# A change to a kernel

A Trainium2 kernel in raw Bass. Each change is traced through the code before it is run; then its result is given, and at the end why.

## The inputs

From the reference program:

~~~python
kernel_name = 'mk_decoder_preln_d2_seqx_r8_ae4f0e'
~~~

The reference program's inputs, by name, type and shape:

~~~text
x: float32 [8, 256, 128]
ctx_1024: float32 [8, 256, 128]
L0_attn_W_q: float32 [128, 128]
L0_attn_W_k: float32 [128, 128]
L0_attn_W_v: float32 [128, 128]
L0_attn_W_o: float32 [128, 128]
L0_xattn_Wq: float32 [128, 128]
L0_xattn_bq: float32 [128]
L0_xattn_Wk: float32 [32, 128]
L0_xattn_bk: float32 [32]
L0_xattn_Wv: float32 [32, 128]
L0_xattn_bv: float32 [32]
L0_xattn_Wo: float32 [128, 128]
L0_xattn_bo: float32 [128]
L0_ffn_W_in: float32 [2040, 128]
L0_ffn_b_in: float32 [2040]
L0_ffn_W_out: float32 [128, 2040]
L1_attn_Wq: float32 [128, 128]
L1_attn_bq: float32 [128]
L1_attn_Wk: float32 [128, 128]
L1_attn_bk: float32 [128]
L1_attn_Wv: float32 [128, 128]
L1_attn_bv: float32 [128]
L1_attn_Wo: float32 [128, 128]
L1_attn_bo: float32 [128]
L1_xattn_Wq: float32 [128, 128]
L1_xattn_bq: float32 [128]
L1_xattn_Wk: float32 [128, 128]
L1_xattn_bk: float32 [128]
L1_xattn_Wv: float32 [128, 128]
L1_xattn_bv: float32 [128]
L1_xattn_We: float32 [128, 256]
L1_xattn_be: float32 [128]
L1_ffn_mosa_router_w: float32 [128, 8]
L1_ffn_mosa_wqkv: float32 [128, 8, 192]
L1_ffn_mosa_wo: float32 [512, 128]
L1_ffn_dense_wqkv: float32 [128, 8, 192]
L1_ffn_dense_wo: float32 [512, 128]
~~~

## The kernel

This version passes the check below. Parts that the changes do not touch are left out, as marked.

~~~python
from contextlib import ExitStack
import numpy as np
import concourse.bass as bass
from concourse import mybir
ALU = mybir.AluOpType
ACT = mybir.ActivationFunctionType
AX_X = mybir.AxisListType.X
F32 = mybir.dt.float32
BF16 = mybir.dt.bfloat16
I32 = mybir.dt.int32
ds = bass.ds
P = 128
B = 8
T = 256
TILES = B * T // P
H = 16
DH = P // H
UNITS = B * H
BPAIRS = B // 2
TAIL = 4
SLOTS = 4
ROUNDS = UNITS // SLOTS
COLS = P // SLOTS
# ... lines 24 to 28 left out
class Sems:
# ... lines 30 to 35 left out
    def clear(self):
        numbers = sorted(s.num for s in self.made.values())
        first = 0
        for i in range(1, len(numbers) + 1):
            if i == len(numbers) or numbers[i] != numbers[i - 1] + 1:
                self.nc.gpsimd.sem_clear(range(numbers[first], numbers[i - 1] + 1))
                first = i
# ... lines 43 to 51 left out
    def step(ins):
        n[0] += 1
        ins.then_inc(chain, 1)
        v.wait_ge(chain, n[0])
# ... lines 56 to 69 left out
def before(i):
    return i + 1
def after(i):
    return i + 2
# ... lines 74 to 82 left out
def prepare_heads(nc, stage, X, ctx_dram, consts, tensors, drams, topk):
    ident = consts["ident"]
    qs, ks, vaug, w, bias, bo, parts = tensors
    w_dram, b_dram, bo_dram, rope_dram = drams
    with ExitStack() as ctx:
        def sb(name, shape, dt=F32):
            return ctx.enter_context(nc.sbuf_tensor(f"{stage}_{name}", shape, dt))
        def bank(name):
            return ctx.enter_context(nc.psum_tensor(f"{stage}_{name}", [P, 2, T], F32))
        sem = Sems(nc, ctx, stage + "p")
# ... lines 93 to 113 left out
        credited = xT_done + xnT_made + v_done + v_made + r_made + d1_made + xn_made + qk_done + part0_made + part1_made + part2_made
# ... lines 115 to 119 left out
        with nc.Block() as block:
# ... lines 121 to 152 left out
            def _(v):
# ... lines 154 to 166 left out
                def rotate_chunk(i, more):
                    if more:
                        normalise_chunk(i + 1)
                    for par in range(2):
# ... lines 171 to 176 left out
                        else:
                            for s in range(2):
                                v.scalar_tensor_tensor(r[:, par, s, :], A[:, s, :], bias[:, 2 * s:2 * s + 1], rope[:, s, :],
                                                       ALU.add, ALU.mult).then_inc(chain, 1)
                                v.scalar_tensor_tensor(r2[:, par, s, :], C[:, s, :], bias[:, 2 * s + 1:2 * s + 2],
                                                       rope[:, 2 + s, :], ALU.add, ALU.mult).then_inc(chain, 1)
                            v.wait_ge(chain, 4)
                            v.sem_clear(chain)
                            v.tensor_tensor(r[:, par], r[:, par], r2[:, par], ALU.add).then_inc(r_made[par], 1)
# ... lines 186 to 188 left out
            def _(act):
# ... lines 190 to 196 left out
                def copy_chunk(i, more):
                    for par in range(2):
                        act.wait_ge(v_done[par], after(i))
                        act.copy(by_batch(vaug)[:, :, ds(i, 1), :, par, 0:DH].rearrange("p k c h d -> p k (c h) d"),
                                 pV[par].rearrange("p k (h d) -> p k h d", d=DH)).then_inc(v_made[par], 1)
# ... lines 202 to 204 left out
                        act.copy(parts[:, ds(i, 1), 0, :, par], r[:, par].unsqueeze(1)).then_inc(part0_made[par], 1)
                    for par in range(2):
                        act.wait_ge(d1_made[par], after(i))
                        act.copy(parts[:, ds(i, 1), 1, :, par], d1[:, par].unsqueeze(1)).then_inc(part1_made[par], 1)
# ... lines 209 to 214 left out
            def _(pe):
# ... lines 216 to 222 left out
                def project_chunk(i, more):
                    for par in range(2):
# ... lines 225 to 227 left out
                        for s in range(2):
                            ins = pe.matmul(pA[par][:, s, :], w[:, 2 * s, :], src[s][:, par, :], start=True, stop=True)
                            if not topk:
# ... lines 231 to 242 left out
def attend_heads(nc, stage, X, consts, tensors, topk, attentions_before):
    ident, ones = consts["ident"], consts["ones"]
    qs, ks, vaug, w, bias, bo, parts = tensors
    with ExitStack() as ctx:
        def sb(name, shape, dt=F32):
            return ctx.enter_context(nc.sbuf_tensor(f"{stage}_{name}", shape, dt))
        def bank(name):
            return ctx.enter_context(nc.psum_tensor(f"{stage}_{name}", [P, 2, T], F32))
        sem = Sems(nc, ctx, stage + "a")
        m8 = sb("m8", [P, SLOTS, 2, 4, 8]) if topk else None
        nmax = sb("nmax", [P, SLOTS, 2])
# ... lines 254 to 303 stand in the diff
            def _(sp):
                for i in range(BPAIRS // 2, BPAIRS):
                    for part in range(3):
                        stack_part(sp, i, part, tensors, consts["stacked"][1])
                sp.wait_ge(consts["stacked"][1], half)
            @block.gpsimd
            def _(pool):
                for s in credited:
                    pool.sem_inc(s, 1)
                pool.memset(vslot[:], 0.0).then_inc(sem("vslot_cleared"), 1)
# ... lines 314 to 320 stand in the diff
                            pool.wait_ge(topk_done[j], after(i))
                            pool.wait_ge(exp_done[j], before(i))
                            pool.sem_inc(sem("waited_pool"), 1)
                            pool.tensor_scalar(nmax[:, j, :], m8[:, j, :, 0, 0], -1.0, 0.0, ALU.mult, ALU.add)\
                                .then_inc(nmax_made[j], 1)
                            pool.wait_ge(exp_done[j], after(i))
                            pool.tensor_tensor(prob[:, j], prob[:, j], prest[:, j % 2], ALU.subtract).then_inc(p_made[j], 1)
# ... lines 328 to 334 stand in the diff
                    n = 0
                    for rnd in range(TOPK // 8):
                        src = pS[j] if rnd == 0 else rest[:, j]
                        for qt in range(2):
                            if rnd:
# ... lines 340 to 342 left out
                        for qt in range(2):
                            v.wait_ge(chain, n - 1)
                            ins = v.match_replace(rest[:, j, qt, :], m8[:, j, qt, rnd, :], src[:, qt, :], LOW)
                            if n < 4 * TOPK // 8 - 1:
                                ins.then_inc(chain, 1)
                            else:
                                ins.then_inc(topk_done[j], 1)
# ... lines 350 to 381 stand in the diff
                with v.Fori(0, B // TAIL) as i:
                    for j in range(TAIL):
                        units = oall[:, ds(i * (TAIL * H) + j // 2 * 2 * H + j % 2, H, step=2), :, :].rearrange("p h q d -> p q h d")
                        v.wait_ge(oT_done[j], before(i))
                        v.reciprocal(rsum[:, j], units[:, :, :, DH]).then_inc(tail, 1)
                        v.wait_ge(tail, 1)
                        v.sem_clear(tail)
                        v.tensor_tensor(on[:, j], units[:, :, :, 0:DH],
                                        rsum[:, j].unsqueeze(3).broadcast_to([P, 2, H, DH]), ALU.mult).then_inc(norm_done[j], 1)
                    for j in range(TAIL):
                        tiles = X[:, ds(i * (2 * TAIL) + j * 2, 2), :]
                        v.wait_ge(y_done[j], after(i))
# ... lines 394 to 437 stand in the diff
                        act.wait_ge(oT_done[j], after(i))
                        act.wait_ge(y_done[j], before(i))
# ... lines 440 to 493 stand in the diff
                        pe.wait_ge(norm_done[j], after(i))
                        pe.wait_ge(onT_made[j], before(i))
                        for qt in range(2):
                            ins = pe.transpose(pOT[j][:, qt * P:(qt + 1) * P],
                                               on[:, j, qt].rearrange("p h d -> p (h d)"), ident[:])
                        ins.then_inc(oT_done[j], 1)
                    for j in range(TAIL):
                        pe.wait_ge(onT_made[j], after(i))
                        pe.wait_ge(x_done[j], before(i))
                        for qt in range(2):
                            pe.matmul(pY[j][:, qt, :], onT[:, j, qt * P:(qt + 1) * P], w[:, 5, :], start=True, stop=False)
                            ins = pe.matmul(pY[j][:, qt, :], ones[0:1, :], bo[:], start=False, stop=True)
                        ins.then_inc(y_done[j], 1)
        sem.clear()
def head_attention(nc, stage, X, ctx_dram, consts, drams, topk, attentions_before):
    with ExitStack() as ctx:
        def sb(name, shape, dt=F32):
            return ctx.enter_context(nc.sbuf_tensor(f"{stage}_{name}", shape, dt))
        tensors = (
            consts["qs"],
            consts["ks"],
            sb("vaug", [P, 2, UNITS, DH + 1]),
# ... lines 516 to 518 left out
            sb("parts", [P, BPAIRS, 3, 2, 2, T], BF16),
        )
        prepare_heads(nc, stage, X, ctx_dram, consts, tensors, drams, topk)
        attend_heads(nc, stage, X, consts, tensors, topk, attentions_before)
DEPTH = 7
# ... lines 524 to 529 stand in the diff
          slice(level(7).start + 512, WIDTH)]
NCHUNK = -(-WIDTH // P)
def tree_ffn(nc, stage, X, consts, drams):
    ident = consts["ident"]
    win_dram, bin_dram, wout_dram = drams
    with ExitStack() as ctx:
        def sb(name, shape, dt=F32):
            return ctx.enter_context(nc.sbuf_tensor(f"{stage}_{name}", shape, dt))
        def bank(name):
            return ctx.enter_context(nc.psum_tensor(f"{stage}_{name}", [P, 512], F32))
        sem = Sems(nc, ctx, stage)
# ... lines 541 to 544 left out
        win = sb("win", [P, WIDTH])
        wout = sb("wout", [P, NCHUNK, P])
        b3 = consts["qs"][0:3].rearrange("p u n -> p (u n)")[:, 0:WIDTH]
        ones3 = sb("ones3", [3, P], BF16)
        xn = sb("xn", [P, 2, P])
        xnT = sb("xnT", [P, 2, P])
# ... lines 551 to 558 stand in the diff
        pY = bank("pY")
        def pair(name):
            return [sem(f"{name}{i}") for i in range(2)]
        xn_made, xT_done, xnT_made, y_done, x_done = (pair(n) for n in ("xn_made", "xT_done", "xnT_made", "y_done", "x_done"))
        logits, silu_made, decided, masked, aT_done, aT_made = (
            [pair(f"{n}{c}_") for c in range(4)] for n in ("logits", "silu", "decided", "masked", "aT_done", "aT_made"))
        credited = xn_made + xT_done + xnT_made + y_done + x_done + sum(
            logits + silu_made + decided[:2] + masked + aT_done + aT_made, [])
        def tiles(eng, step, finish):
            step(0, 0, None, 1)
            step(0, 1, 0, 0)
            with eng.Fori(1, TILES // 2) as i:
                step(i, 0, i - 1, 1)
                step(i, 1, i, 0)
            finish(TILES // 2 - 1, 1)
        def chunk_groups(g):
            return range(4 * g, 4 * g + 4)
        def rows(k):
            return min(P, WIDTH - k * P)
        with nc.Block() as block:
# ... lines 579 to 591 stand in the diff
                for s in credited:
                    pool.sem_inc(s, 1)
                pool.memset(ones3[:], 1.0).then_inc(sem("ones3_made"), 1)
# ... lines 595 to 607 stand in the diff
                chain = sem("path_chain")
                def start(i, par):
                    v.wait_ge(xT_done[par], before(i))
                    v.tensor_scalar(xn[:, par], X[:, ds(i * 2 + par, 1), :], mean[:, ds(i * 2 + par, 1)],
                                    rstd[:, ds(i * 2 + par, 1)], ALU.subtract, ALU.mult).then_inc(xn_made[par], 1)
                def end(i, par):
                    n = 0
                    for d in range(DEPTH):
# ... lines 616 to 627 left out
                        v.tensor_tensor(path[:, par, up.start:mid], path[:, par, lv], path[:, par, mid:up.stop],
                                        ALU.subtract).then_inc(chain, 1)
                        n += 1
                        if d >= DEPTH - 2:
                            v.wait_ge(chain, n)
                            v.sem_inc(decided[c][par], 1)
                    v.sem_clear(chain)
                    for c in range(4):
# ... lines 636 to 641 stand in the diff
                def step(i, par, before_i, before_par):
# ... lines 643 to 650 stand in the diff
                    act.wait_ge(xT_done[par], after(i))
                    act.wait_ge(logits[3][par], before(i))
                    act.copy(xnT[:, par], pX[:, 0:P]).then_inc(xnT_made[par], 1)
                    for c in range(4):
# ... lines 655 to 658 left out
                        act.activation(acts[:, par, CHUNKS[c]], pL[c][:, 0:size], ACT.Silu).then_inc(silu_made[c][par], 1)
                def end(i, par):
                    for g in range(4):
                        act.wait_ge(aT_done[g][par], after(i))
                        if g == 0:
                            act.wait_ge(y_done[par], before(i))
                        for k in chunk_groups(g)[-1:]:
                            n = rows(k)
                        if n == P:
                            ins = act.copy(actsT[:, par, 4 * g:4 * g + 4, :].rearrange("p k n -> p (k n)"), pT[g % 2][:])
                        else:
                            act.copy(actsT[:, par, 4 * g:4 * g + 3, :].rearrange("p k n -> p (k n)"), pT[g % 2][:, 0:3 * P])
                            ins = act.copy(actsT[0:n, par, 4 * g + 3, :], pT[g % 2][0:n, 3 * P:4 * P])
                        ins.then_inc(aT_made[g][par], 1)
                def step(i, par, before_i, before_par):
                    start(i, par)
                    if before_i is not None:
                        end(before_i, before_par)
                tiles(act, step, end)
            @block.tensor
            def _(pe):
                pe.wait_ge(sem("w_in"), 48)
                pe.wait_ge(sem("b3_in"), 48)
                pe.wait_ge(sem("ones3_made"), 1)
                def start(i, par, before_i, before_par):
# ... lines 684 to 686 left out
                    pe.transpose(pX[:, 0:P], xn[:, par], ident[:]).then_inc(xT_done[par], 1)
                    pe.wait_ge(xnT_made[par], after(i))
                    for c in range(4):
# ... lines 690 to 693 left out
                        pe.matmul(pL[c][:, 0:size], ones3[:], b3[:, CHUNKS[c]], start=False, stop=True).then_inc(logits[c][par], 1)
                def end(i, par):
# ... lines 696 to 705 left out
                    pe.wait_ge(x_done[1 - par], after(i - 1) if par == 0 else after(i))
# ... lines 707 to 711 left out
                    ins.then_inc(y_done[par], 1)
                def step(i, par, before_i, before_par):
                    start(i, par, before_i, before_par)
                    if before_i is not None:
                        end(before_i, before_par)
                tiles(pe, step, end)
        sem.clear()
def entangled_attention(nc, stage, X, ctx_dram, consts, drams):
    ident, ones = consts["ident"], consts["ones"]
    w_dram, b_dram, bvrow_dram = drams
    with ExitStack() as ctx:
        def sb(name, shape, dt=F32):
            return ctx.enter_context(nc.sbuf_tensor(f"{stage}_{name}", shape, dt))
        def bank(name):
            return ctx.enter_context(nc.psum_tensor(f"{stage}_{name}", [P, 2, T], F32))
        sem = Sems(nc, ctx, stage)
# ... lines 728 to 740 left out
        vaug = sb("vaug", [P, 2, 2, P + 1])
        entT = sb("entT", [P, 2, T])
        nmax = sb("nmax", [P, 2, 2])
        prob = sb("prob", [P, 2, 2, T])
        probT = sb("probT", [P, 2, 2, T])
        rsum = sb("rsum", [P, 2, 2])
        pX, pQK, pVT, pV, pE, pS, pPT, pO = (bank(n) for n in ("pX", "pQK", "pVT", "pV", "pE", "pS", "pPT", "pO"))
# ... lines 748 to 764 left out
        with nc.Block() as block:
# ... lines 766 to 777 left out
            def _(v):
# ... lines 779 to 795 left out
                def end(i, par):
# ... lines 797 to 813 left out
            def _(act):
# ... lines 815 to 825 left out
                def end(i, par):
                    act.wait_ge(nmax_made[par], after(i))
                    act.wait_ge(t_done[par], before(i))
                    for qt in range(2):
                        ins = act.activation(prob[:, par, qt, :], pS[:, qt, :], ACT.Exp, bias=nmax[:, par, qt:qt + 1])
                    ins.then_inc(exp_done[par], 1)
# ... lines 832 to 835 left out
            def _(pe):
# ... lines 837 to 860 left out
                def end(i, par):
# ... lines 862 to 885 left out
HW = 64
K = T // 8
MASKED = -1e30
def route_tokens(nc, stage, X, consts, shared, drams):
    ident = consts["ident"]
    xn_all, xnT_all, slots = shared
    with ExitStack() as ctx:
        def sb(name, shape, dt=F32):
            return ctx.enter_context(nc.sbuf_tensor(f"{stage}r_{name}", shape, dt))
        def bank(name):
            return ctx.enter_context(nc.psum_tensor(f"{stage}r_{name}", [P, 2, T], F32))
        sem = Sems(nc, ctx, stage + "r")
        ROWS = NH * B
# ... lines 899 to 905 left out
        scores = sb("scores", [ROWS, T])
# ... lines 907 to 948 left out
                def step(ins):
                    n[0] += 1
                    ins.then_inc(chain, 1)
                    v.wait_ge(chain, n[0])
# ... lines 953 to 1000 left out
def dense_heads(nc, stage, X, consts, shared, drams):
    ident = consts["ident"]
    xn_all, xnT_all, slots = shared
    HP = NH // 2
    with ExitStack() as ctx:
        def sb(name, shape, dt=F32):
            return ctx.enter_context(nc.sbuf_tensor(f"{stage}d_{name}", shape, dt))
        def bank(name, shape=(P, 2, T)):
            return ctx.enter_context(nc.psum_tensor(f"{stage}d_{name}", list(shape), F32))
        sem = Sems(nc, ctx, stage + "d")
# ... lines 1011 to 1013 left out
        identb = sb("identb", [P, P], BF16)
        causal = sb("causal", [P, P], BF16)
# ... lines 1016 to 1018 left out
        vaug = sb("vaug", [P, 2, 2, 2, HW + 1])
        nmax = sb("nmax", [P, 2, 2, 2])
        prob = sb("prob", [P, 2, 2, 2, T])
        probT = sb("probT", [P, 2, 3, P])
        rsum = sb("rsum", [P, 2, 2, 2])
        on = sb("on", [P, 2, HP, 2, HW])
        onT = sb("onT", [P, 2, HP, P])
        pA, pC, pV, pPT, pO, pM = (bank(n) for n in ("pA", "pC", "pV", "pPT", "pO", "pM"))
        pS = bank("pS", (P, 2, 2, T))
# ... lines 1028 to 1034 left out
        t_done, probT_made = (t0_done, t1_done), (probT0_made, probT1_made)
        batch_names = ("xb_made", "oT0_done", "oT1_done", "onT0_made", "onT1_made", "y_done", "x_done")
        bmade = {n: sem(n) for n in batch_names}
        xb_made, oT0_done, oT1_done, onT0_made, onT1_made, y_done, x_done = (bmade[n] for n in batch_names)
        BLOCKS = ((0, 0), (0, 1), (1, 1))
        def near(b, hp):
            b, hp = b + hp // HP, hp % HP
            return b, hp, b * 2 + hp // 2, hp % 2
# ... lines 1043 to 1055 left out
        with nc.Block() as block:
# ... lines 1057 to 1083 left out
            def _(v):
# ... lines 1085 to 1091 left out
                def maxima(b, hp, i, par):
                    v.wait_ge(s_done[par], after(i))
                    v.wait_ge(exp_done[par], before(i))
                    v.tensor_reduce(nmax[:, par, 0, :], pS[:, :, 0, 0:P], AX_X, ALU.max, negate=True)
                    v.tensor_reduce(nmax[:, par, 1, :], pS[:, :, 1, :], AX_X, ALU.max, negate=True).then_inc(nmax_made[par], 1)
                def evacuate(b, hp, i, par):
                    _, _, li, lp = near(b, hp - 1)
                    v.wait_ge(t_done[1][par], after(i))
                    v.wait_ge(o_done[lp], after(li))
                    v.tensor_copy(probT[:, 1], flatPT).then_inc(probT_made[1][par], 1)
# ... lines 1102 to 1113 left out
                def add(b):
                    v.wait_ge(y_done, after(b))
                    v.tensor_tensor(X[:, ds(b * 2, 2), :], X[:, ds(b * 2, 2), :], pM[:, :, 0:P], ALU.add).then_inc(x_done, 1)
                def step(b, hp, first, last):
                    if follows(b) and hp == 2:
                        lift(b - 1)
                    maxima(*near(b, hp))
                    if not last:
                        tables(*near(b, hp + 1))
                    if not first:
                        evacuate(*near(b, hp - 1))
                        normalise(*near(b, hp - 1))
                    if follows(b) and hp == 3:
                        add(b - 1)
                def finish(b):
                    evacuate(*near(b, -1))
                    normalise(*near(b, -1))
                    lift(b - 1)
                    add(b - 1)
# ... lines 1133 to 1135 left out
            def _(act):
                def place_v(b, hp, i, par):
                    act.wait_ge(v_done[par], after(i))
                    act.wait_ge(o_done[par], before(i))
                    act.copy(vaug[:, par, :, :, 0:HW], pV[:, :, 0:P].rearrange("p k (x d) -> p k x d", x=2)).then_inc(v_made[par], 1)
                def exponentials(b, hp, i, par):
                    act.wait_ge(nmax_made[par], after(i))
                    act.wait_ge(t_done[1][par], before(i))
                    for x in range(2):
                        for qt in range(2):
                            n = (qt + 1) * P
                            ins = act.activation(prob[:, par, x, qt, 0:n], pS[:, x, qt, 0:n], ACT.Exp, bias=nmax[:, par, qt, x:x + 1])
                    ins.then_inc(exp_done[par], 1)
                def evacuate(b, hp, i, par):
                    _, _, li, lp = near(b, hp - 1)
                    act.wait_ge(t_done[0][par], after(i))
                    act.wait_ge(o_done[lp], after(li))
                    act.copy(probT[:, 0], flatPT).then_inc(probT_made[0][par], 1)
                def lift(b):
                    act.wait_ge(oT0_done, after(b))
                    act.wait_ge(y_done, before(b))
                    act.copy(onT[:, 0], pM[:].rearrange("p a (k q) -> p (a k) q", k=2)).then_inc(onT0_made, 1)
                def step(b, hp, first, last):
                    if follows(b) and hp == 1:
                        lift(b - 1)
                    exponentials(*near(b, hp))
                    if not first:
                        evacuate(*near(b, hp - 1))
                    if not last:
                        place_v(*near(b, hp + 1))
                def finish(b):
                    evacuate(*near(b, -1))
                    lift(b - 1)
                place_v(*near(0, 0))
                units(act, step, finish)
            @block.tensor
            def _(pe):
                pe.wait_ge(sem("w_in"), 48)
                pe.wait_ge(sem("mask_made"), 4)
                def project_qk(b, hp, i, par):
                    _, _, li, lp = near(b, hp - 1)
                    pe.wait_ge(r2_made[lp], after(li))
                    for s in range(2):
                        pe.matmul(pA[:, s, :], w[:, 2 * s, hp, :], xnT_all[:, ds(b * T, T)], start=True, stop=True)
                        ins = pe.matmul(pC[:, s, :], w[:, 2 * s + 1, hp, :], xnT_all[:, ds(b * T, T)], start=True, stop=True)
                    ins.then_inc(qk_done[par], 1)
                def project_v(b, hp, i, par):
                    _, _, li, lp = near(b, hp - 1)
                    if hp == 0:
                        pe.wait_ge(xb_made, after(b))
                    pe.wait_ge(v_made[lp], after(li))
                    for kt in range(2):
                        ins = pe.matmul(pV[:, kt, 0:P], xb[:, kt * P:(kt + 1) * P], w[:, 4, hp, :], start=True, stop=True)
                    ins.then_inc(v_done[par], 1)
                def scores(b, hp, i, par):
# ... lines 1191 to 1205 stand in the diff
                        _, _, li, lp = near(b, hp - 1)
                        pe.wait_ge(exp_done[par], after(i))
                        pe.wait_ge(probT_made[1][lp], after(li))
                    else:
                        pe.wait_ge(probT_made[0][par], after(i))
                    for j, (kt, qt) in enumerate(BLOCKS):
                        ins = pe.transpose(flatPT[:, j, :], prob[:, par, x, qt, kt * P:(kt + 1) * P], ident[:])
                    ins.then_inc(t_done[x][par], 1)
                def products(b, hp, i, par):
                    _, _, li, lp = near(b, hp - 1)
                    pe.wait_ge(v_made[par], after(i))
                    pe.wait_ge(on_made[lp], after(li))
                    for x in range(2):
                        pe.wait_ge(probT_made[x][par], after(i))
                        pe.matmul(o[:, 0, x, :], probT[:, x, 0, :], vaug[:, par, 0, x, :], start=True, stop=True)
                        pe.matmul(o[:, 1, x, :], probT[:, x, 1, :], vaug[:, par, 0, x, :], start=True, stop=False)
                        ins = pe.matmul(o[:, 1, x, :], probT[:, x, 2, :], vaug[:, par, 1, x, :], start=False, stop=True)
                    ins.then_inc(o_done[par], 1)
                def turn(b, qt):
                    if qt == 0:
                        pe.wait_ge(on_made[1], b * 2 + 3)
                        pe.wait_ge(x_done, before(b))
# ... lines 1228 to 1233 left out
                def project_out(b):
# ... lines 1235 to 1238 left out
                    ins.then_inc(y_done, 1)
# ... lines 1240 to 1256 left out
                def finish(b):
                    transposes(*near(b, -1), 0)
                    transposes(*near(b, -1), 1)
                    products(*near(b, -1))
                    turn(b - 1, 0)
                    turn(b - 1, 1)
                    project_out(b - 1)
# ... lines 1264 to 1267 left out
def sparse_heads(nc, stage, X, consts, shared, drams):
    ident = consts["ident"]
    xn_all, xnT_all, slots = shared
    with ExitStack() as ctx:
        def sb(name, shape, dt=F32):
            return ctx.enter_context(nc.sbuf_tensor(f"{stage}m_{name}", shape, dt))
        def bank(name):
            return ctx.enter_context(nc.psum_tensor(f"{stage}m_{name}", [P, 2, T], F32))
        sem = Sems(nc, ctx, stage + "m")
# ... lines 1277 to 1280 left out
        identb = sb("identb", [P, P], BF16)
# ... lines 1282 to 1289 left out
        vaug = sb("vaug", [P, 2, HW + 1])
        nmax = sb("nmax", [P, 2])
        prob = sb("prob", [P, 2, P])
        probT = sb("probT", [P, 2, P])
# ... lines 1294 to 1298 left out
        pG, pQ, pQs, pV, pS, pT, pO, pY = (bank(n) for n in ("pG", "pQ", "pQs", "pV", "pS", "pT", "pO", "pY"))
# ... lines 1300 to 1308 left out
        with nc.Block() as block:
# ... lines 1310 to 1368 left out
                    v.tensor_reduce(nmax[:], pS[:, :, 0:P], AX_X, ALU.max, negate=True).then_inc(made["nmax_made"], 1)
# ... lines 1370 to 1372 left out
                    v.tensor_copy(probT[:], pT[:, :, 0:P]).then_inc(made["probT_made"], 1)
# ... lines 1374 to 1385 left out
                    v.tensor_tensor(X[:, ds(b * 2, 2), :], X[:, ds(b * 2, 2), :], pY[:, :, 0:P], ALU.add).then_inc(made["x_done"], 1)
# ... lines 1387 to 1422 left out
            def _(pe):
# ... lines 1424 to 1455 left out
                def project_v(b):
                    pe.wait_ge(made["v_made"], before(b))
                    for n in range(NH):
                        rows = slice(n % 4 * K, n % 4 * K + K)
                        ins = pe.matmul(pV[rows, n // 4, 0:HW], xgT[:, n * K:(n + 1) * K], w[:, n, 4, :], start=True, stop=True,
                                        skip_group_check=True)
                    ins.then_inc(made["v_done"], 1)
                def step(b, more):
# ... lines 1464 to 1494 left out
                    for n in range(NH):
                        rows = slice(n % 4 * K, n % 4 * K + K)
                        ins = pe.matmul(pG[rows, n // 4, 0:P], avT[:, n // 4, rows], wo[:, n, :], start=True, stop=True,
                                        skip_group_check=True)
# ... lines 1499 to 1524 left out
def build(nc, ins, out, stages=(1, 2, 3, 4, 5, 6)):
    with ExitStack() as ctx:
        def sb(name, shape, dt=F32):
            return ctx.enter_context(nc.sbuf_tensor(name, shape, dt))
        X = sb("X", [P, TILES, P])
        ident = sb("ident", [P, P])
        ones = sb("ones", [P, P])
        stack_ctx = ExitStack()
        qs = stack_ctx.enter_context(nc.sbuf_tensor("qs", [P, UNITS, T], BF16))
        ks = stack_ctx.enter_context(nc.sbuf_tensor("ks", [P, UNITS, T], BF16))
# ... lines 1535 to 1592 left out
def lay_out(x):
# ... lines 1594 to 1605 left out
    def rows(q, k, v, swap):
# ... lines 1607 to 1651 left out
    ins = {k: nc.dram_tensor(f"in_{k}", v.shape, mybir.dt.from_np(v.dtype), kind="ExternalInput").ap()
           for k, v in arrays.items()}
# ... lines 1654 to 1657 left out
~~~

## The check

Each version is built for the chip and then run in the instruction-level simulator with its race detector on. The run must end, and the outputs must be finite and agree with the reference within bounds. A version can fail by a data race, a semaphore race, a deadlock, NaN or inf, wrong values, a read of memory that it has not written, or a refusal by the build. The simulator fills memory that was never written with NaN and refuses most reads of bytes that still belong to an earlier tile.

## Change 1, to the kernel above

~~~diff
--- before.py
+++ after.py
@@ -254,50 +254,56 @@
         prob = sb("prob", [P, SLOTS, 2, T])
         rest = sb("rest", [P, SLOTS, 2, T]) if topk else None
         prest = sb("prest", [P, 2, 2, T]) if topk else None
-        probT = sb("probT", [P, SLOTS, 2, T])
+        SETS = 1 if topk else 2
+        probT = [sb(f"probT{c}", [P, SLOTS, 2, T]) for c in range(SETS)]
         vslot = sb("vslot", [P, 2, SLOTS, COLS])
         oT = sb("oT", [P, T])
         oall = parts[:, 0:BPAIRS // 2].rearrange("p c t s a n -> p (c t s a n)").bitcast(F32)[:, 0:UNITS * 2 * (DH + 1)]\
             .rearrange("p (u q d) -> p u q d", q=2, d=DH + 1)
         rsum = sb("rsum", [P, TAIL, 2, H])
         on = prob[:, 0:TAIL, :, 0:P].rearrange("p j q (h d) -> p j q h d", d=DH)
-        onT = probT[:, 0:TAIL, 0, :]
+        onT = probT[0][:, 0:TAIL, 0, :]
         pS = [bank(f"pS{i}") for i in range(SLOTS)]
-        pPT = [bank(f"pPT{i}") for i in range(2)]
-        bankO, bankQ = bank("pO"), bank("pQ")
+        banksPT = [bank(f"pPT{i}") for i in range(3)]
+        pPT, last_use = [banksPT[i] for i in (0, 1, 2, 1)], (4, 2, 4, 2)
+        bankO = bank("pO")
         pO = bankO[:, 0, :]
-        pQ = bankQ[:, :, 0:P]
+        pQ = bankO[:, 1, :].rearrange("p (q c) -> p q c", q=2)
         pOT = [t[:, 0, :] for t in pS]
-        pY = [t[:, :, 0:P] for t in pPT + [bankO, bankQ]]
-        s_done, nmax_made, exp_done, p_made, t_done, probT_made, pv_done, topk_done = (
+        pY = [t[:, :, 0:P] for t in banksPT + [bankO]]
+        s_done, nmax_made, exp_done, p_made, t_done, probT_made, topk_done = (
             [sem(f"{n}{j}") for j in range(SLOTS)]
-            for n in ("s_done", "nmax_made", "exp_done", "p_made", "t_done", "probT_made", "pv_done", "topk_done"))
+            for n in ("s_done", "nmax_made", "exp_done", "p_made", "t_done", "probT_made", "topk_done"))
         v_placed = [sem(f"v_placed{j}") for j in range(SLOTS)]
-        o_lifted, o_turned, o_kept = sem("o_lifted"), sem("o_turned"), sem("o_kept")
+        pv_done, o_lifted, o_turned, o_kept = sem("pv_done"), sem("o_lifted"), sem("o_turned"), sem("o_kept")
         norm_done, oT_done, onT_made, y_done, x_done = (
             [sem(f"{n}{j}") for j in range(TAIL)] for n in ("norm_done", "oT_done", "onT_made", "y_done", "x_done"))
-        credited = (s_done + nmax_made + exp_done + p_made + t_done + probT_made + pv_done + topk_done + v_placed
-                    + [o_lifted, o_turned, o_kept] + norm_done + oT_done + onT_made + y_done + x_done)
+        credited = (s_done + nmax_made + exp_done + p_made + t_done + probT_made + topk_done + v_placed
+                    + [pv_done, o_lifted, o_turned, o_kept] + norm_done + oT_done + onT_made + y_done + x_done)
         dve_evacuates = () if topk else (0, 2)
-        def near(i, j):
-            return i + j // SLOTS, j % SLOTS
+        def near(i, j, c):
+            return i + j // SLOTS, j % SLOTS, (c + j // SLOTS) % SETS
+        def set_free(i):
+            return before(i) if SETS == 1 else i
         def keep(i, copy):
             copy(oall[:, ds(i * SLOTS, SLOTS), :, :].rearrange("p a q d -> p q a d"),
                  pQ.rearrange("p q (a d) -> p q a d", a=SLOTS)[:, :, :, 0:DH + 1]).then_inc(o_kept, 1)
         def rounds(eng, step, finish, pause=None):
             for j in range(SLOTS):
-                step(0, j, True, False)
+                step(0, j, 0, True, False)
+            def middle(k):
+                for c in (1, 0):
+                    for j in range(SLOTS):
+                        step(k * 2 + (1 if c else 2), j, c % SETS, False, False)
             if pause:
-                with eng.Fori(1, ROUNDS // 2 - 1) as i:
-                    for j in range(SLOTS):
-                        step(i, j, False, False)
+                with eng.Fori(0, ROUNDS // 4 - 1) as k:
+                    middle(k)
                 pause()
-            with eng.Fori(ROUNDS // 2 - 1 if pause else 1, ROUNDS - 1) as i:
-                for j in range(SLOTS):
-                    step(i, j, False, False)
+            with eng.Fori(ROUNDS // 4 - 1 if pause else 0, ROUNDS // 2 - 1) as k:
+                middle(k)
             for j in range(SLOTS):
-                step(ROUNDS - 1, j, False, True)
-            finish(ROUNDS - 1)
+                step(ROUNDS - 1, j, 1 % SETS, False, True)
+            finish(ROUNDS - 1, 1 % SETS)
         half = 16 * 2 * len(TERMS) * BPAIRS // 2 * (attentions_before + 1)
         with nc.Block() as block:
             @block.sync
@@ -314,7 +320,7 @@
                 pool.wait_ge(sem("vslot_cleared"), 1)
                 with pool.Fori(0, ROUNDS) as i:
                     for j in range(SLOTS):
-                        pool.wait_ge(pv_done[j], before(i))
+                        pool.wait_ge(pv_done, before(i))
                         pool.tensor_copy(vslot[:, :, j, 0:DH + 1].unsqueeze(2), vaug[:, :, ds(i * SLOTS + j, 1), :])\
                             .then_inc(v_placed[j], 1)
                         if topk:
@@ -328,7 +334,7 @@
             @block.vector
             def _(v):
                 chain = sem("topk_chain")
-                def largest(i, j):
+                def largest(i, j, c):
                     v.wait_ge(s_done[j], after(i))
                     v.wait_ge(exp_done[j], before(i))
                     v.sem_inc(sem("waited_dve"), 1)
@@ -350,32 +356,32 @@
                             n += 1
                     v.wait_ge(chain, 4 * TOPK // 8 - 1)
                     v.sem_clear(chain)
-                def maxima(i, j):
+                def maxima(i, j, c):
                     v.wait_ge(s_done[j], after(i))
                     v.wait_ge(exp_done[j], before(i))
                     v.tensor_reduce(nmax[:, j, :], pS[j][:], AX_X, ALU.max, negate=True).then_inc(nmax_made[j], 1)
-                def evacuate(i, j):
+                def evacuate(i, j, c):
                     if j in dve_evacuates:
                         v.wait_ge(t_done[j], after(i))
-                        v.wait_ge(pv_done[j], before(i))
-                        v.tensor_copy(probT[:, j], pPT[j % 2][:]).then_inc(probT_made[j], 1)
+                        v.wait_ge(pv_done, set_free(i))
+                        v.tensor_copy(probT[c][:, j], pPT[j][:]).then_inc(probT_made[j], 1)
                 search = largest if topk else maxima
-                def step(i, j, first, last):
+                def step(i, j, c, first, last):
                     if not last or j + 2 < SLOTS:
-                        search(*near(i, j + 2))
+                        search(*near(i, j + 2, c))
                     if not first or j > 0:
-                        evacuate(*near(i, j - 1))
+                        evacuate(*near(i, j - 1, c))
                     if not first and j == 3:
                         keep_round(i - 1)
                 def keep_round(i):
                     if not topk:
                         v.wait_ge(o_turned, after(i))
                         keep(i, v.tensor_copy)
-                def finish(i):
-                    evacuate(i, SLOTS - 1)
+                def finish(i, c):
+                    evacuate(i, SLOTS - 1, c)
                     keep_round(i)
-                search(0, 0)
-                search(0, 1)
+                search(0, 0, 0)
+                search(0, 1, 0)
                 rounds(v, step, finish)
                 v.wait_ge(o_kept, after(ROUNDS - 1))
                 tail = sem("tail_chain")
@@ -394,44 +400,44 @@
                         v.tensor_tensor(tiles, tiles, pY[j], ALU.add).then_inc(x_done[j], 1)
             @block.scalar
             def _(act):
-                def exponentials(i, j):
+                def exponentials(i, j, c):
                     act.wait_ge(nmax_made[j], after(i))
                     act.wait_ge(t_done[j], before(i))
                     if topk:
-                        li, lj = near(i, j - 2)
+                        li, lj, _ = near(i, j - 2, c)
                         act.wait_ge(p_made[lj], after(li))
                         for qt in range(2):
                             act.activation(prest[:, j % 2, qt, :], rest[:, j, qt, :], ACT.Exp, bias=nmax[:, j, qt:qt + 1])
                     for qt in range(2):
                         ins = act.activation(prob[:, j, qt, :], pS[j][:, qt, :], ACT.Exp, bias=nmax[:, j, qt:qt + 1])
                     ins.then_inc(exp_done[j], 1)
-                def evacuate(i, j):
+                def evacuate(i, j, c):
                     if j not in dve_evacuates:
                         act.wait_ge(t_done[j], after(i))
-                        act.wait_ge(pv_done[j], before(i))
-                        act.copy(probT[:, j], pPT[j % 2][:]).then_inc(probT_made[j], 1)
+                        act.wait_ge(pv_done, set_free(i))
+                        act.copy(probT[c][:, j], pPT[j][:]).then_inc(probT_made[j], 1)
                 def lift(i):
-                    act.wait_ge(pv_done[SLOTS - 1], after(i))
+                    act.wait_ge(pv_done, after(i))
                     act.wait_ge(o_turned, before(i))
                     act.copy(oT[:], pO).then_inc(o_lifted, 1)
                 def keep_round(i):
                     if topk:
                         act.wait_ge(o_turned, after(i))
                         keep(i, act.copy)
-                def step(i, j, first, last):
+                def step(i, j, c, first, last):
+                    if not last or j + 1 < SLOTS:
+                        exponentials(*near(i, j + 1, c))
                     if not first and j == 2:
                         lift(i - 1)
-                    if not last or j + 1 < SLOTS:
-                        exponentials(*near(i, j + 1))
                     if not first or j > 0:
-                        evacuate(*near(i, j - 1))
+                        evacuate(*near(i, j - 1, c))
                     if not first and j == 3:
                         keep_round(i - 1)
-                def finish(i):
-                    evacuate(i, SLOTS - 1)
+                def finish(i, c):
+                    evacuate(i, SLOTS - 1, c)
                     lift(i)
                     keep_round(i)
-                exponentials(0, 0)
+                exponentials(0, 0, 0)
                 rounds(act, step, finish)
                 with act.Fori(0, B // TAIL) as i:
                     for j in range(TAIL):
@@ -440,54 +446,53 @@
                         act.activation(onT[:, j], pOT[j], ACT.Identity, bias=bias[:, 4:5]).then_inc(onT_made[j], 1)
             @block.tensor
             def _(pe):
-                def scores(i, j):
+                def scores(i, j, c):
                     pe.wait_ge(exp_done[j], before(i))
                     unit = ds(i * SLOTS + j, 1)
                     for qt in range(2):
                         ins = pe.matmul(pS[j][:, qt, :], qs[0:KROWS, unit, qt * P:(qt + 1) * P],
                                         ks[0:KROWS, unit, :], start=True, stop=True)
                     ins.then_inc(s_done[j], 1)
-                def transposes(i, j):
+                def transposes(i, j, c):
                     pe.wait_ge((p_made if topk else exp_done)[j], after(i))
-                    li, lj = near(i, j - 2)
+                    li, lj, _ = near(i, j - last_use[j], c)
                     pe.wait_ge(probT_made[lj], after(li))
                     for kt in range(2):
                         for qt in range(2):
-                            ins = pe.transpose(pPT[j % 2][:, kt, qt * P:(qt + 1) * P], prob[:, j, qt, kt * P:(kt + 1) * P], ident[:])
+                            ins = pe.transpose(pPT[j][:, kt, qt * P:(qt + 1) * P], prob[:, j, qt, kt * P:(kt + 1) * P], ident[:])
                     ins.then_inc(t_done[j], 1)
-                def products(i, j):
-                    pe.wait_ge(probT_made[j], after(i))
-                    pe.wait_ge(v_placed[j], after(i))
-                    if j == 0:
-                        pe.wait_ge(o_lifted, before(i))
+                def products(i, c):
+                    pe.wait_ge(o_kept, before(i))
+                    for j in range(SLOTS):
+                        pe.wait_ge(probT_made[j], after(i))
+                        pe.wait_ge(v_placed[j], after(i))
                     for kt in range(2):
-                        ins = pe.matmul(pO[j * COLS:(j + 1) * COLS, :], vslot[:, kt, j, :], probT[:, j, kt, :],
-                                        start=(kt == 0), stop=(kt == 1), skip_group_check=True)
-                    ins.then_inc(pv_done[j], 1)
+                        for j in range(SLOTS):
+                            ins = pe.matmul(pO[j * COLS:(j + 1) * COLS, :], vslot[:, kt, j, :], probT[c][:, j, kt, :],
+                                            start=(kt == 0), stop=(kt == 1), skip_group_check=True)
+                    ins.then_inc(pv_done, 1)
                 def turn(i):
                     pe.wait_ge(o_lifted, after(i))
-                    pe.wait_ge(o_kept, before(i))
                     for qt in range(2):
                         ins = pe.transpose(pQ[:, qt, :], oT[:, qt * P:(qt + 1) * P], ident[:])
                     ins.then_inc(o_turned, 1)
-                def step(i, j, first, last):
+                def step(i, j, c, first, last):
                     if not last or j + 3 < SLOTS:
-                        scores(*near(i, j + 3))
+                        scores(*near(i, j + 3, c))
                     if not first and j == 3:
                         turn(i - 1)
-                    transposes(i, j)
-                    if not first or j >= 2:
-                        products(*near(i, j - 2))
-                def finish(i):
-                    products(i, SLOTS - 2)
-                    products(i, SLOTS - 1)
+                    transposes(i, j, c)
+                    if not first and j == 0:
+                        products(i - 1, (c + 1) % SETS)
+                def finish(i, c):
+                    products(i, c)
                     turn(i)
                 def second_half():
                     pe.wait_ge(consts["stacked"][1], half)
                 pe.wait_ge(consts["zeroed"], consts["zeroed_by"])
                 pe.wait_ge(consts["stacked"][0], half)
                 for j in range(3):
-                    scores(0, j)
+                    scores(0, j, 0)
                 rounds(pe, step, finish, second_half)
                 with pe.Fori(0, B // TAIL) as i:
                     for j in range(TAIL):
@@ -524,6 +529,7 @@
 TREES = 8
 NODES = 2 ** (DEPTH + 1) - 1
 WIDTH = TREES * NODES
+BROWS = 120
 def level(d):
     return slice(TREES * (2 ** d - 1), TREES * (2 ** (d + 1) - 1))
 CHUNKS = [slice(0, level(5).stop), level(6), slice(level(7).start, level(7).start + 512),
@@ -551,8 +557,8 @@
         acts = sb("acts", [P, 2, WIDTH])
         path = sb("path", [P, 2, WIDTH], BF16)
         actsT = sb("actsT", [P, 2, NCHUNK, P])
-        brow = actsT[0:1, 0].rearrange("p k n -> p (k n)")[:, 0:WIDTH]
-        bparts = acts[0:1].rearrange("p a n -> p (a n)").bitcast(BF16)[:, 0:3 * WIDTH].rearrange("p (c n) -> p c n", c=3)
+        bspread = sb("bspread", [BROWS, WIDTH // BROWS])
+        bparts = sb("bparts", [BROWS, 3, WIDTH // BROWS], BF16)
         pL = [bank(f"pL{c}") for c in range(4)]
         pX = bank("pX")
         pT = [bank(f"pT{c}") for c in range(2)]
@@ -579,13 +585,13 @@
             @block.sync
             def _(sp):
                 sp.dma_start(win[:], win_dram).then_inc(sem("w_in"), 16)
-                sp.dma_start(brow, bin_dram).then_inc(sem("b_in"), 16)
+                sp.dma_start(bspread[:], bin_dram.rearrange("a (p n) -> (a p) n", p=BROWS)).then_inc(sem("b_in"), 16)
                 full = (NCHUNK - 1) * P
                 sp.dma_start(wout[:, 0:NCHUNK - 1, :], wout_dram[0:full, :].rearrange("(k p) n -> p k n", p=P)).then_inc(sem("w_in"), 16)
                 sp.dma_start(wout[0:WIDTH - full, NCHUNK - 1, :], wout_dram[full:WIDTH, :]).then_inc(sem("w_in"), 16)
                 sp.wait_ge(sem("b_split"), 4)
                 for i in range(3):
-                    sp.dma_start(b3[i:i + 1, :], bparts[0:1, i, :]).then_inc(sem("b3_in"), 16)
+                    sp.dma_start(b3[i:i + 1, :].rearrange("a (p n) -> a p n", p=BROWS), bparts[:, i, :]).then_inc(sem("b3_in"), 16)
                 sp.wait_ge(sem("b3_in"), 48)
             @block.gpsimd
             def _(pool):
@@ -595,13 +601,13 @@
                 pool.memset(path[:, :, level(0)], 1.0).then_inc(sem("root_made"), 1)
                 split = sem("b_split")
                 pool.wait_ge(sem("b_in"), 16)
-                pool.tensor_copy(bparts[0:1, 0, :], brow).then_inc(split, 1)
+                pool.tensor_copy(bparts[:, 0, :], bspread[:]).then_inc(split, 1)
                 pool.wait_ge(split, 1)
-                pool.tensor_tensor(brow, brow, bparts[0:1, 0, :], ALU.subtract).then_inc(split, 1)
+                pool.tensor_tensor(bspread[:], bspread[:], bparts[:, 0, :], ALU.subtract).then_inc(split, 1)
                 pool.wait_ge(split, 2)
-                pool.tensor_copy(bparts[0:1, 1, :], brow).then_inc(split, 1)
+                pool.tensor_copy(bparts[:, 1, :], bspread[:]).then_inc(split, 1)
                 pool.wait_ge(split, 3)
-                pool.tensor_tensor(bparts[0:1, 2, :], brow, bparts[0:1, 1, :], ALU.subtract).then_inc(split, 1)
+                pool.tensor_tensor(bparts[:, 2, :], bspread[:], bparts[:, 1, :], ALU.subtract).then_inc(split, 1)
             @block.vector
             def _(v):
                 layernorm_stats(v, sem, X, stats, mean, rstd, lntmp)
@@ -636,6 +642,7 @@
                         v.wait_ge(silu_made[c][par], after(i))
                         v.tensor_tensor(acts[:, par, CHUNKS[c]], acts[:, par, CHUNKS[c]], path[:, par, CHUNKS[c]],
                                         ALU.mult).then_inc(masked[c][par], 1)
+                def add(i, par):
                     v.wait_ge(y_done[par], after(i))
                     v.tensor_tensor(X[:, ds(i * 2 + par, 1), :], X[:, ds(i * 2 + par, 1), :], pY[:, 0:P].unsqueeze(1),
                                     ALU.add).then_inc(x_done[par], 1)
@@ -643,8 +650,14 @@
                     start(i, par)
                     if before_i is not None:
                         end(before_i, before_par)
+                    if not (isinstance(i, int) and i == 0):
+                        add(i - 1, par)
+                def finish(i, par):
+                    end(i, par)
+                    add(i, 0)
+                    add(i, 1)
                 v.wait_ge(sem("root_made"), 1)
-                tiles(v, step, end)
+                tiles(v, step, finish)
             @block.scalar
             def _(act):
                 def start(i, par):
@@ -1191,15 +1204,14 @@
                     _, _, li, lp = near(b, hp - 1)
                     pe.wait_ge(r_made[par], after(i))
                     pe.wait_ge(exp_done[lp], after(li))
-                    for x in range(2):
-                        rows = slice(x * HW, (x + 1) * HW)
-                        for qt in range(2):
-                            n = (qt + 1) * P
-                            q = r[rows, par, 0, qt * P:(qt + 1) * P]
-                            if qt:
-                                pe.matmul(pS[:, x, qt, 0:P], q, r[rows, par, 1, 0:P], start=True, stop=True)
-                            pe.matmul(pS[:, x, qt, n - P:n], q, r[rows, par, 1, n - P:n], start=True, stop=False)
-                            ins = pe.matmul(pS[:, x, qt, n - P:n], identb[:], causal[:], start=False, stop=True)
+                    for qt in range(2):
+                        for kt in range(qt + 1):
+                            for x in range(2):
+                                rows = slice(x * HW, (x + 1) * HW)
+                                pe.matmul(pS[:, x, qt, kt * P:(kt + 1) * P], r[rows, par, 0, qt * P:(qt + 1) * P],
+                                          r[rows, par, 1, kt * P:(kt + 1) * P], start=True, stop=(kt < qt))
+                        for x in range(2):
+                            ins = pe.matmul(pS[:, x, qt, qt * P:(qt + 1) * P], identb[:], causal[:], start=False, stop=True)
                     ins.then_inc(s_done[par], 1)
                 def transposes(b, hp, i, par, x):
                     if x == 0:
~~~

### Trace

1. Hunks in order.
 - attend_heads setup: `probT` becomes a list of `SETS` buffers. The banks become four `pS`, three `banksPT` and one `bankO`, and `pQ` moves to the second half of `bankO`. `pv_done` becomes one semaphore. `near` and `rounds` carry a set index `c`, and `set_free(i)` is new.
 - Pool: waits on the single `pv_done`.
 - Vector: `evacuate` uses `probT[c]`, `pPT[j]` and `set_free(i)`.
 - Scalar: the same, and `lift` now follows `exponentials`.
 - Tensor: `transposes` uses `last_use`; `products` does four slots at once, issued at `j == 0` of the next round after `transposes`.
 - tree_ffn: `BROWS`; the bias is split over 120 partitions; the X add moves to `add`, one step group later.
 - dense_heads: the matmul order in `scores` changes.

2. Bank count. `[P, 2, T]` F32 is 2*256*4 = 2048 bytes, one bank. Four `pS`, three `banksPT` and `bankO` make 8 banks, as 4+2+2 did. Space: the non-topk form adds 4*2*256*4 = 8192 bytes. The topk form holds `rest` 8192, `prest` 4096 and `m8` 1024 extra but one set, so it remains the larger of the two attend allocations and does not grow.

3. Rounds. UNITS = 128 and ROUNDS = 32. `middle(0)` runs i = 1 with c = 1, then i = 2 with c = 0. `middle(14)` runs 29 and 30, and the tail runs 31 with c = 1. With the pause, k = 0..6 covers rounds 1..14 and k = 7..14 covers 15..30, the same split as before. Odd rounds use set 1 and even rounds set 0.

4. Is a probT set free when written? With two sets `set_free(i)` is i: one credit plus i-1 finished rounds, so rounds 0..i-2 are done, and round i-2 is the last reader of that set. For i = 0 the wait is for 0 and passes. With one set it is i+1, so round i-1 is done. Both values are right.

5. Are transpose banks protected? `last_use` is (4, 2, 4, 2). Slot 0 waits for (i-1, 0), slot 1 for (i-1, 3), slot 2 for (i-1, 2), slot 3 for (i, 1). Slots 1 and 3 share bank 1, so each wait names that bank's last evacuation.

6. Can `pO` and `pQ` collide in `bankO`? `products(i)` waits `o_kept` at `before(i)`, so the copy of round i-1 has finished. `lift(i)` waits `pv_done`, `turn(i)` waits `o_lifted`, and `keep(i)` waits `o_turned`. The chain is serial. The `o_kept` wait removed from `turn` is covered by the one in `products`, earlier on the PE queue. The start flags act per quadrant: the Trainium skill's PSUM page says first_mm clears the bank over the written quadrants, and each slot owns 32 partitions. kt = 0 of slot j+1 therefore does not clear slot j's bits.

7. Non-topk progress, round i. PE `transposes(i, 0)` needs `exp_done[0]`, from ACT step (i-1, 3), and the evacuation of (i-1, 0), from DVE step (i-1, 1). `products(i-1)` needs slot 3's evacuation, which ACT issues in step (i, 0) after `exponentials(i, 1)`. That one needs `nmax` from DVE step (i-1, 3) and `t_done[1]` of round i-1, both earlier. `keep(i-2)` needs `turn(i-2)` on PE in step (i-1, 3), which needs `lift(i-2)` on ACT in step (i-1, 2), which needs `products(i-2)` on PE in step (i-1, 0). No cycle appears here, and Pool only copies `vslot`.

8. Topk progress: what does `transposes(1, 0)` wait for? The line is `pe.wait_ge((p_made if topk else exp_done)[j], after(i))`, so `p_made[0]` must reach 3. The credit gives 1 and Pool's round 0 gives 2. The third increment comes only from Pool's `pool.tensor_tensor(prob[:, j], ...).then_inc(p_made[j], 1)` in round 1, slot 0.
 Pool's body for that slot begins with `pool.wait_ge(pv_done, before(i))`, which for i = 1 asks for 2. The credit supplies 1; the second increment is the end of `products(0)`.
 PE issues `products(0)` in `step(1, 0, ...)`: first `scores(1, 3)`, then `transposes(i, j, c)`, and only then `if not first and j == 0: products(i - 1, ...)`. So PE stands at `transposes(1, 0)`, whose increment Pool holds back until `products(0)`, which is behind that wait on PE.

9. Could something break this circle? `p_made` has no other increment in the attend code, and it is credited once. `pv_done` is incremented only in `products` and by the one credit. Pool's wait precedes its topk work in the same instruction stream, and the printed Pool lines run without a gap from the `vslot` copy to the `p_made` increment. Neither queue skips a wait. In the earlier form `pv_done[0]` of round 0 came from `products(0, 0)` in PE step (0, 2), ahead of `transposes(1, 0)`, and slots 2 and 3 were asked for only after `p_made[0]` of the round. Merging the four semaphores and postponing the products closes the circle on every schedule. The callers that pass `topk` are left out, but the kernel carries full code for both settings.

10. tree_ffn bias. WIDTH is 8*255 = 2040, and 2040/120 = 17. `bspread` is written by DMA before Pool reads it at `b_in` 16. `bparts` parts 0, 1 and 2 are written with a wait between each pair, and the DMAs wait `b_split` at 4. The destination view is `[1, 120, 17]` against a source of `[120, 17]`: equal element counts and partition first on each side. How the builder matches the ranks is not shown.

11. tree_ffn add. `step(1, 0)` adds (0, 0) and `step(1, 1)` adds (0, 1). The last trip, i = 7, adds round 6, and `finish(7, 1)` adds (7, 0) and (7, 1). PE's end for (i, 1) waits `x_done[0]` at `after(i)`, made in DVE step (i+1, 0) after `end(i, 1)`, whose inputs precede it. PE's end for (i, 0) waits `x_done[1]` of i-1, made in DVE step (i, 1). `pY` has one owner at a time.

12. dense_heads `scores`. In `pS` the index x spans 2*256*4 = 2048 bytes, so the two row tiles x = 0 and x = 1 write different banks. Within bank x the order is: start of qt 0, its mask, the closed (1, 0) group, start of (1, 1), its mask. No start falls inside an open group, so sums survive.

13. Weighing. The cycle in step 8 is certain as soon as a topk stage reaches round 1. The only doubts are the rank match of step 10 and the unseen call. The forecast is a hang, with PE at `p_made[0]` and Pool at `pv_done`.

Verdict before the run: it deadlocks (chance of passing: 4 in 100).

### Result

The version deadlocked.

~~~text
DeadlockException: Deadlock detected!
simulate(): machine quiescent with 5 timeline(s) still parked — deadlock:
  Core 0: PL waits for PE, PE waits for PL.
  The program has branches, so an instruction said to be still to come may never run.
  Core 0: PL is stuck at I-9932 (FusedRegOps, just before kernel.py:324): s4a_pv_done (Sem244) is 1 and must be >= 2. PE I-6425 (Matmult, kernel.py:471) would add 1, but comes 16 instructions after I-6404, where PE is stuck; 5 more instructions would add to it.
  Core 0: PE is stuck at I-6404 (EventSemaphore, just before kernel.py:462): s4a_p_made0 (Sem124) is 2 and must be >= 3. PL I-5322 (TensorTensor, kernel.py:333) adds 1 on each pass of its loop, and PL is stuck in that loop at I-9932.
  Core 0: ACT is stuck at I-6118 (EventSemaphore, just before kernel.py:410): s4a_nmax_made0 (Sem116) is 2 and must be >= 3. PL I-5320 (TensorScalarPtr, kernel.py:330) adds 1 on each pass of its loop, and PL is stuck in that loop at I-9932.
  Core 0: SP is stuck at I-7018 (EventSemaphore, just after kernel.py:81): barrier_Pool_Activation_PE_DVE_SP_release (Sem97) is 0 and must be >= 1. PL I-7021 (EventSemaphore, just before kernel.py:41) would add 4, but comes 26 instructions after I-9932, where PL is stuck; 10 more instructions would add to it.
  Core 0: DVE is stuck at I-5670 (EventSemaphore, just before kernel.py:347): s4a_s_done0 (Sem112) is 3 and must be >= 4. PE I-6444 (Matmult, kernel.py:453) would add 1, but comes 20 instructions after I-6404, where PE is stuck; 3 more instructions would add to it.
~~~

## Trying a fix

Step 8 found it: Pool holds at `s4a_pv_done`, 1 of 2, while PE holds at `s4a_p_made0`, 2 of 3. ACT, at `s4a_nmax_made0`, also lacks Pool's work, so reordering PE alone fails; Pool must place the slots after all four slots' top-k work.

~~~diff
--- before.py
+++ after.py
@@ -321,7 +321,4 @@
                 with pool.Fori(0, ROUNDS) as i:
                     for j in range(SLOTS):
-                        pool.wait_ge(pv_done, before(i))
-                        pool.tensor_copy(vslot[:, :, j, 0:DH + 1].unsqueeze(2), vaug[:, :, ds(i * SLOTS + j, 1), :])\
-                            .then_inc(v_placed[j], 1)
                         if topk:
                             pool.wait_ge(topk_done[j], after(i))
@@ -332,4 +329,8 @@
                             pool.wait_ge(exp_done[j], after(i))
                             pool.tensor_tensor(prob[:, j], prob[:, j], prest[:, j % 2], ALU.subtract).then_inc(p_made[j], 1)
+                    pool.wait_ge(pv_done, before(i))
+                    for j in range(SLOTS):
+                        pool.tensor_copy(vslot[:, :, j, 0:DH + 1].unsqueeze(2), vaug[:, :, ds(i * SLOTS + j, 1), :])\
+                            .then_inc(v_placed[j], 1)
             @block.vector
             def _(v):
~~~

Pool now makes `nmax` and `p_made` of round i without `products(i-1)`. ACT can pass `exponentials(i, 1)` and evacuate slot 3 of round i-1, PE can pass `transposes(i, 0)` and finish those products, and only then does Pool refill `vslot`. `products(i)` still waits for every `v_placed`. No count or space changes. The remaining risk is a second fault in stages the deadlock hid, such as `dense_heads`. Chance of passing: 88 in 100.

The patched version passed the check.

The run confirms that the deadlock is gone. The patched version was not run on a chip. The patch cures the fault by moving the placement within Pool's own queue; it adds no wait, and the one on `pv_done` still guards `vslot`. The cause's "after all four slots' top-k work" is false: by the printed waits, after slot 1's is enough. The forecast's "without `products(i-1)`" fails for `p_made[3]`, since `exponentials(i, 3)` follows `evacuate(i, 0)`, which waits for those products.

## Why change 1 failed

The deciding rule comes from the code: each queue meets its waits in program order, so an increment behind a wait cannot help to satisfy it. Before the change the wait on `pv_done[0]` was harmless, because `products(0, 0)` ran in PE step (0, 2), before `transposes(1, 0)`. A chip would hang too: the Trainium skill's page "Debugging Trainium Hangs" names unsatisfiable semaphore waits as a cause.

The trace in hindsight. Step 8 decided it, and step 9 rightly closed off other increments. The trace missed a second edge of the same knot: ACT's evacuations of slots 2 and 3 of round 0 sit behind `exponentials(1, 0)`, where the message shows ACT parked on `nmax_made0`, and that of slot 3 also sits behind `exponentials(1, 1)`. Both wait on Pool's work of round 1, so issuing the products earlier on PE would not have been enough. The left-out `topk` callers are settled by the hang in stage s4a. The rank question of step 10 is settled for the checker, since the patched version keeps those lines and passed. Steps 11 and 12 named no fault, and their lines are kept as well.

To carry over. When the producer of an increment is issued later, as when per-slot semaphores are merged into one per round, check for each consumer whether its wait now stands in front of an increment that the producer's own queue needs first, following evacuations on third engines too.
